# A change to a kernel

A Trainium2 kernel in Tile for eight cores. Each change is traced through the code before it is run; then its result is given, and at the end why.

## The inputs

From the reference program:

~~~python
kernel_name = 'mk_macaron_d1_jaxref_r4_713f3a'
~~~

The reference program's inputs, by name, type and shape, before any split over the cores:

~~~text
L0_attn_x: bfloat16 [8, 512, 256]
L0_attn_Wqkv: bfloat16 [4, 768, 256]
L0_attn_bqkv: bfloat16 [4, 768]
L0_attn_Wo: bfloat16 [4, 256, 256]
L0_attn_bo: bfloat16 [4, 256]
L0_ffn_Wc: bfloat16 [256, 32, 4]
L0_ffn_bc: bfloat16 [32, 4]
L0_ffn_W1: bfloat16 [32, 4, 256, 32]
L0_ffn_b1: bfloat16 [32, 4, 32]
L0_ffn_W2: bfloat16 [32, 4, 256, 32]
L0_ffn_b2: bfloat16 [32, 4, 256]
~~~

## The kernel

This version passes the check below.

~~~python
from contextlib import ExitStack
from concourse import mybir
from concourse.masks import make_identity
from concourse.libnrt import PhysicalAddress, logical_to_physical_core_id
from concourse.replica_groups import get_dma_mask_from_physical
CH = ("core_a", "core_b", "hbm")
BF = mybir.dt.bfloat16
F32 = mybir.dt.float32
ALU = mybir.AluOpType
ACTF = mybir.ActivationFunctionType
AX = mybir.AxisListType
ENG = mybir.EngineType
def input_shard_spec():
    return {
        "L0_attn_x": (CH, None, None),
        "L0_ffn_W1": (CH, None, None, None),
        "L0_ffn_W2": (CH, None, None, None),
        "L0_attn_Wqkv": (("core_a", "core_b"), "hbm", None),
        "L0_attn_Wo": (("core_a", "core_b"), "hbm", None),
    }
def kernel(tc, ins, outs):
    nc = tc.nc
    x = ins["L0_attn_x"]
    out = outs[0]
    with (
        tc.sbuf_pool(name="per", bufs=1) as per,
        tc.sbuf_pool(name="wk", bufs=2) as wk,
        tc.psum_pool(name="ps", bufs=1) as ps,
    ):
        turn = {"A": 0, "B": 0}
        ring = {"A": ("S", "T"), "B": ("Q", "C", "K", "C")}
        nbuf = {"S": 2, "T": 2, "C": 2, "Q": 1, "K": 1}
        def bank(tag, dt=F32, shape=None):
            shape = shape or ([128, 512] if dt == F32 else [128, 1024])
            if tag in turn:
                r = ring[tag]
                t = r[turn[tag] % len(r)]
                turn[tag] += 1
                tag = t
            return ps.tile(shape, dt, name="bk" + tag, tag=tag, bufs=nbuf[tag])
        pid = nc.sync.partition_id()
        w1s = per.tile([128, 16, 64], BF, name="w1s")
        xb = per.tile([128, 4, 256], BF, name="xb")
        wc = per.tile([128, 2, 128], BF, name="wc")
        w2s = per.tile([128, 4, 8, 32], BF, name="w2s")
        tieL = per.tile([128, 128], BF, name="tieL")
        was = per.tile([128, 4, 256], BF, name="was")
        b1 = per.tile([128, 128], BF, name="b1")
        b2 = per.tile([128, 256], BF, name="b2")
        bqkv = per.tile([128, 768], BF, name="bqkv")
        bo = per.tile([128, 256], BF, name="bo")
        nc.vector.memset(tieL[:], 0.0)
        nc.vector.memset(tieL[0:3, :], 1.0)
        nc.vector.memset(bqkv[:], 0.0)
        with tc.manual_schedule(engines={ENG.SP, ENG.Activation}):
            nc.sync.dma_start(out=w1s[:], in_=ins["L0_ffn_W1"][:, :, :, :].rearrange("e s (p h) f -> p (e s) (h f)", h=2))
            nc.scalar.dma_start(out=xb[:], in_=x[0].rearrange("(k p) d -> p k d", p=128))
            nc.sync.dma_start(out=wc[:], in_=ins["L0_ffn_Wc"][:, :, :].rearrange("(h p) e s -> p h (e s)", p=128))
            nc.scalar.dma_start(out=w2s[:].rearrange("p e q f -> p e (q f)"), in_=ins["L0_ffn_W2"][:, :, :, :].rearrange("e s (p q) f -> (s p) e (q f)", q=8))
            nc.sync.dma_start(out=tieL[0:1, :], in_=ins["L0_ffn_bc"][:, :].rearrange("e s -> (e s)").unsqueeze(0))
            nc.sync.dma_start(out=bqkv[0:4, :], in_=ins["L0_attn_bqkv"][:, :])
            nc.sync.dma_start(out=b1[:], in_=ins["L0_ffn_b1"][:, :, :].rearrange("e s f -> e (s f)").unsqueeze(0).to_broadcast([4, 32, 128]))
            nc.sync.dma_start(out=b2[:], in_=ins["L0_ffn_b2"][:, :, :].rearrange("e s d -> (e s) d"))
        order = tc.manual_schedule(engines={ENG.PE, ENG.DVE, ENG.Activation, ENG.Pool})
        order.__enter__()
        W1 = per.tile([128, 8, 1024], BF, name="W1")
        W2 = [per.tile([128, 8, 512], BF, name=f"W2{h}") for h in range(2)]
        WQ = per.tile([128, 8, 768], BF, name="WQ")
        WO = per.tile([128, 8, 256], BF, name="WO")
        ident = per.tile([128, 128], BF, name="ident")
        warm = per.tile([1, 1], F32, name="warm")
        nc.vector.memset(warm[:], 0.0)
        nc.scalar.activation(warm[:], warm[:], ACTF.Exp)
        mhalf = per.tile([128, 2], F32, name="mhalf")
        nc.vector.memset(mhalf[:], -0.5)
        tieF = per.tile([3, 32], F32, name="tieF")
        tieV = per.tile([3, 32], F32, name="tieV")
        tieH = per.tile([3, 32], BF, name="tieH")
        tieR = per.tile([128, 32], BF, name="tieR")
        masks = per.tile([128, 2], F32, name="masks")
        auxm = per.tile([128, 2], F32, name="auxm")
        ablk = per.tile([128, 32, 4, 16], BF, name="ablk")
        dmask = per.tile([128, 64], BF, name="dmask")
        bvD = per.tile([128, 2, 4, 128], BF, name="bvD")
        b2p = per.tile([128, 256], BF, name="b2p")
        bop = per.tile([128, 256], F32, name="bop")
        x1r = per.tile([128, 4, 256], F32, name="x1r")
        mpads = [per.tile([128, 2, 272], BF, name=f"mpad{j}") for j in range(4)]
        vps = [per.tile([128, 16, 17], BF, name=f"vp{j}") for j in range(4)]
        x1 = per.tile([128, 4, 256], F32, name="x1")
        x2 = per.tile([128, 4, 256], F32, name="x2")
        x1h = per.tile([128, 4, 256], BF, name="x1h")
        x1l = per.tile([128, 4, 256], BF, name="x1l")
        bof = per.tile([128, 256], F32, name="bof")
        ident2 = per.tile([128, 128], BF, name="ident2")
        xaT = per.tile([128, 2, 4, 128], BF, name="xaT")
        oTs = [per.tile([128, 2, 128], BF, name=f"oT{i}") for i in range(3)]
        oTp = per.tile([128, 2, 128, 4], BF, name="oTp")
        yTs = per.tile([128, 2, 128, 4], BF, name="yTs")
        ym = [per.tile([128, 256], BF, name=f"ym{j}") for j in range(4)]
        ys = [per.tile([128, 8, 256], BF, name=f"ys{j}") for j in range(4)]
        lns = {}
        def ln_t(v, k):
            st = wk.tile([128, 6], F32, name="st", tag="st", bufs=4)
            nc.vector.bn_stats(st[:], v)
            lns["t", k] = st
        def ln_pair(k, eps=1e-5):
            mv = wk.tile([128, 2, 2], F32, name="mvp", tag="mvp", bufs=2)
            for j in range(2):
                nc.vector.bn_aggr(mv[:, j], lns["t", k + j][:])
            ve = wk.tile([128, 2], F32, name="vep", tag="vep", bufs=2)
            nc.vector.tensor_scalar(ve[:], mv[:, :, 1], eps, None, ALU.add)
            rs = wk.tile([128, 2], F32, name="rsp", tag="rsp", bufs=2)
            nc.gpsimd.tensor_tensor(rs[:], ve[:], mhalf[:], ALU.pow)
            for j in range(2):
                lns["m", k + j], lns["r", k + j] = mv[:, j], rs[:, j:j + 1]
        def ln_a(v, o, k):
            nm = wk.tile([128, 1], F32, name="nm", tag="nm", bufs=4)
            nc.vector.scalar_tensor_tensor(nm[:], lns["m", k][:, 0:1], -1.0, lns["r", k], ALU.mult, ALU.mult)
            nc.scalar.activation(o, v, ACTF.Identity, bias=nm[:], scale=lns["r", k])
        def ln_p(v, o, k):
            nc.vector.tensor_scalar(o, v, lns["m", k][:, 0:1], lns["r", k], ALU.subtract, ALU.mult)
        def transposed(xn, k):
            pt = bank("S", BF, [128, 2, 128])
            for h in range(2):
                nc.tensor.transpose(pt[:, h, :], xn[:, k, h * 128:(h + 1) * 128], ident[:])
            return pt
        xn1 = wk.tile([128, 4, 256], BF, name="xn", tag="xn")
        make_identity(nc, ident[:])
        nc.gpsimd.iota(tieF[:], pattern=[[1, 32]], base=0, channel_multiplier=0, allow_small_or_imprecise_dtypes=True)
        nc.vector.memset(dmask[:], 0.0)
        for s in range(4):
            nc.vector.memset(dmask[32 * s:32 * s + 32, 16 * s:16 * s + 16], 1.0)
        nc.vector.tensor_scalar(ident2[:], ident[:], 2.0, None, ALU.mult)
        nc.vector.tensor_scalar(tieV[:], tieF[:], 1e-6 / 31.0, None, ALU.mult)
        nc.vector.tensor_copy(tieH[:], tieV[:])
        nc.vector.memset(tieR[:], 0.0)
        nc.vector.tensor_sub(tieR[0:3, :], tieV[:], tieH[:])
        nc.vector.tensor_copy(tieR[0:2, :], tieH[0:2, :])
        nc.vector.memset(tieR[0:1, :], 1.0)
        idv = ident[:].rearrange("p (r q c) -> p q r c", r=4, q=2)
        for q in range(2):
            nc.vector.tensor_reduce(masks[:, q:q + 1], idv[:, q], AX.XY, ALU.add)
            nc.vector.tensor_reduce(auxm[:, q:q + 1], idv[:, 1 - q, :, 0:1], AX.XY, ALU.add)
        for b in (1, 3):
            nc.gpsimd.memset(ablk[:, 8 * b:8 * b + 8], 0.0)
        w1m = per.tile([128, 4, 2, 4, 32], BF, name="w1m")
        nc.vector.tensor_copy(w1m[:].rearrange("p e h s f -> p e s h f"),
                              w1s[:].rearrange("p (e s) (h f) -> p e s h f", s=4, h=2))
        W1v = W1[:].rearrange("p r (e h q) -> p (r e) h q", e=4, h=2)
        WQv = WQ[:].rearrange("p r (c h q) -> p r c h q", c=3, h=2)
        WOv = WO[:].rearrange("p r (h q) -> p r h q", h=2)
        stack = ExitStack()
        cc = stack.enter_context(tc.collective(replica_groups=[list(range(8))],
                                               shared_outs=[W1[:], W2[0][:], W2[1][:], WQ[:], WO[:]], sems=5))
        def send(j, dst, src):
            inc = cc.remote_dma_broadcast_einops(dst[:], src, remote_sem=cc.sems[j], repeat="R p f -> S p R f")
            return lambda: cc.wait_inc(cc.sems[j], inc, acquire=[dst[:]])
        arrive = send(0, W1, w1m[:].rearrange("p a b c d -> p (a b c d)"))
        arrive()
        w2m = [per.tile([128, 4, 128], BF, name=f"w2m{h}") for h in range(2)]
        def flip_w2(h):
            nc.vector.transpose(out=w2m[h][:], in_=w2s[:, :, 4 * h:4 * h + 4, :].rearrange("p e q f -> p e (q f)"))
        ln_t(xb[:, 0, :], 0)
        ln_t(xb[:, 1, :], 1)
        ln_pair(0)
        ln_t(xb[:, 2, :], 2)
        ln_t(xb[:, 3, :], 3)
        ln_p(xb[:, 0, :], xn1[:, 0, :], 0)
        ln_pair(2)
        ln_p(xb[:, 1, :], xn1[:, 1, :], 1)
        flip_w2(0)
        ln_p(xb[:, 2, :], xn1[:, 2, :], 2)
        ln_p(xb[:, 3, :], xn1[:, 3, :], 3)
        flip_w2(1)
        def send_w2():
            waits = [send(1 + h, W2[h], w2m[h][:].rearrange("p a b -> p (a b)")) for h in range(2)]
            for w in waits:
                w()
            late = [(was[:, 0:3, :], ins["L0_attn_Wqkv"][0].rearrange("(c p) d -> p c d", p=128), was[0:1, 0, 0:1]),
                    (was[:, 3, :], ins["L0_attn_Wo"][0], was[0:1, 3, 0:1]),
                    (bo[:], ins["L0_attn_bo"][:, :].unsqueeze(0).to_broadcast([32, 4, 256]), bo[0:1, 0:1])]
            for d, i, t in late:
                nc.gpsimd.memset(t, 0.0)
            for d, i, t in late:
                nc.sync.dma_start(out=d, in_=i)
            nc.gpsimd.memset(bvD[:], 0.0)
            nc.gpsimd.tensor_copy(b2p[:].rearrange("p (c b) -> p b c", c=8), b2[:].rearrange("p (b c) -> p b c", c=8))
            for j in range(4):
                nc.gpsimd.memset(mpads[j][:], 0.0)
                nc.gpsimd.memset(vps[j][:], 1.0)
            nc.gpsimd.memset(oTp[:], 0.0)
            nc.gpsimd.memset(yTs[:], 0.0)
        def bias_constants():
            pb = bank("A", BF, [128, 2, 4])
            for j in range(2):
                nc.tensor.transpose(pb[:, j, :], bqkv[0:4, (4 + j) * 128:(5 + j) * 128], ident[0:4, 0:4])
            for i in range(4):
                nc.vector.tensor_copy(bvD[:, :, i, i::4], pb[:, 0:2, i:i + 1].to_broadcast([128, 2, 32]))
        def send_wa():
            nc.gpsimd.tensor_scalar(bo[:], bo[:], 0.25, 0.0, ALU.mult, ALU.add)
            pt = bank("A", BF)
            for c in range(4):
                for h in range(2):
                    nc.tensor.transpose(pt[:, (c * 2 + h) * 128:(c * 2 + h + 1) * 128],
                                        was[:, c, h * 128:(h + 1) * 128], ident[:])
            waits = []
            quarter = lambda o, i: nc.scalar.activation(o, i, ACTF.Identity, scale=0.25)
            for j, dst, a, b, copy in ((3, WQ, 0, 768, nc.vector.tensor_copy), (4, WO, 768, 1024, quarter)):
                wam = per.tile([128, b - a], BF, name=f"wam{j}")
                copy(wam[:], pt[:, a:b])
                waits.append(send(j, dst, wam[:]))
            for w in waits:
                w()
            stack.close()
        def fill(tag, n, cold=False):
            b = bank(tag)
            for _ in range(n):
                nc.tensor.matmul(b[:], ident[:], (bqkv[:, 0:512] if cold else W1[:, 0, 0:512]), start=True, stop=True)
        def ffn(src, dst, xn, pre=None, post=None):
            permT = wk.tile([128, 512], BF, name="permT", tag="permT")
            perm = wk.tile([128, 4, 128], BF, name="perm", tag="perm")
            G = wk.tile([128, 2, 128, 16], BF, name="G", tag="G", bufs=1)
            wb, gb, xnT, ib = {}, {}, {}, {}
            def turn(k):
                wb[k] = bank("C" if pre and k > 1 else "AB"[k // 2])
                pt = wb[k][:, 0:128].bitcast(BF)
                for h in range(2):
                    nc.tensor.transpose(pt[:, h * 128:(h + 1) * 128], xn[:, k, h * 128:(h + 1) * 128], ident[:])
                nc.tensor.matmul(wb[k][:, 128:256].rearrange("p (n t) -> p n t", t=32), tieL[:],
                                 tieR[:].unsqueeze(1).to_broadcast([128, 4, 32]), start=True, stop=False)
                xnT[k] = wk.tile([128, 2, 128], BF, name="xnT", tag="xnT", bufs=4)
                nc.scalar.copy(xnT[k][:].rearrange("p h t -> p (h t)"), pt)
            def logits(k):
                lg = wb[k][:, 128:256].rearrange("p (n t) -> p n t", t=32)
                for h in range(2):
                    nc.tensor.matmul(lg, wc[:, h, :], xnT[k][:, h, :], start=False, stop=(h == 1))
            def pick(*ks):
                mx = {k: wk.tile([128, 4], F32, name="mx", tag="mx", bufs=4) for k in ks}
                lg = {k: wb[k][:, 128:256].rearrange("p (n t) -> p n t", t=32) for k in ks}
                for k in ks:
                    nc.vector.tensor_reduce(mx[k][:], lg[k], AX.X, ALU.max)
                for k in ks:
                    nc.vector.tensor_tensor(permT[:, 128 * k:128 * k + 128].rearrange("p (n t) -> p n t", t=32), lg[k],
                                            mx[k][:].unsqueeze(2).to_broadcast([128, 4, 32]), ALU.is_equal)
            def choose(k):
                pp = wb[k][:, 256:320].bitcast(BF)
                nc.tensor.transpose(pp, permT[:, k * 128:(k + 1) * 128], ident[:])
                nc.scalar.copy(perm[:, k, :], pp)
            def gather_start(a, fills=0):
                if a not in gb:
                    gb[a] = [bank("AB"[a], shape=[128, 2, 2, 128]) for _ in range(4)]
                for _ in range(fills):
                    nc.tensor.matmul(gb[a][0][:].rearrange("p a b c -> p (a b c)"), ident[:], W1[:, 0, 0:512], start=True, stop=True)
            def gather(a):
                gather_start(a)
                for i in range(2):
                    k = 2 * a + i
                    for h in range(2):
                        for j in range(4):
                            nc.tensor.matmul(gb[a][j][:, i, h, :], xn[32 * j:32 * j + 32, k, h::2],
                                             perm[32 * j:32 * j + 32, k, :], start=True, stop=True)
            def spread(a, js=range(4)):
                for j in js:
                    o = G[:, :, :, 8 * a + j:8 * a + 8:4].rearrange("p h e k -> p k h e")
                    if j % 2:
                        nc.scalar.copy(o, gb[a][j][:])
                    else:
                        nc.vector.tensor_copy(o, gb[a][j][:])
            def bias():
                for b in range(4):
                    ib[b] = bank("A")
                    r = slice(32 * b, 32 * b + 32)
                    nc.tensor.matmul(ib[b][:], b1[r], ident[r, 40 * b:40 * b + 8].unsqueeze(2).to_broadcast([32, 8, 64]),
                                     start=True, stop=False)
            def inner(b):
                for e8 in range(8):
                    e = 8 * b + e8
                    for h in range(2):
                        nc.tensor.matmul(ib[b][:, e8 * 64:(e8 + 1) * 64], W1v[:, e, h, :],
                                         G[:, h, 4 * e:4 * e + 4, :].rearrange("p s n -> p (s n)"),
                                         start=False, stop=(h == 1 and e8 == 7))
                if b % 2:
                    iv = ib[b][:].rearrange("p (e s n) -> p e s n", e=8, s=4)
                    for s in range(4):
                        nc.scalar.activation(ablk[32 * s:32 * s + 32, 8 * b:8 * b + 8, s, :],
                                             iv[32 * s:32 * s + 32, :, s, :], ACTF.Relu)
                else:
                    nc.vector.scalar_tensor_tensor(ablk[:, 8 * b:8 * b + 8].rearrange("p e s n -> p e (s n)"),
                                                   ib[b][:].rearrange("p (e q) -> p e q", e=8), 0.0,
                                                   dmask[:].unsqueeze(1).to_broadcast([128, 8, 64]), ALU.max, ALU.mult)
            rpT = [wk.tile([128, 16, 128], BF, name=f"rpT{h}", tag=f"rpT{h}", bufs=1) for h in range(2)]
            rp, sb = {}, {}
            def outer(b, h, scalar, halves=False):
                rb = bank("A" if b > 1 else "B")
                for e8 in range(8):
                    e = 8 * b + e8
                    nc.tensor.matmul(rb[:, e8 * 64:(e8 + 1) * 64], W2[h][:, e // 4, (e % 4) * 128:(e % 4) * 128 + 128],
                                     ablk[:, e].rearrange("p s n -> p (s n)"), start=True, stop=True)
                f = nc.scalar.copy if scalar else nc.vector.tensor_copy
                o = rpT[h][:, :, 32 * b:32 * b + 32].rearrange("p n e -> p e n")
                i = rb[:].rearrange("p (e n) -> p e n", n=16)
                if not halves:
                    f(o, i)
                    return
                f(o[:, :, 0:8], i[:, :, 0:8])
                return lambda: f(o[:, :, 8:16], i[:, :, 8:16])
            def back(k, hs=(0, 1), tag=None):
                if k not in rp:
                    rp[k] = wk.tile([128, 4, 256], BF, name="rp", tag="rp", bufs=4)
                for h in hs:
                    tb = bank(tag or "AB"[k // 2], BF, [128, 512])
                    for j in range(4):
                        nc.tensor.transpose(tb[:, j * 128:(j + 1) * 128], rpT[h][:, 4 * k + j, :], ident[:])
                    scalar = k % 2 if len(hs) == 1 else h
                    cp = nc.scalar.copy if scalar else nc.vector.tensor_copy
                    cp(rp[k][:, :, 128 * h:128 * h + 128], tb[:].rearrange("p (j c) -> p j c", j=4))
            def scatter(k):
                sb[k] = bank("BBAA"[k] if pre else "TQCC"[k], shape=[128, 256])
                if not pre:
                    nc.tensor.matmul(sb[k][:].rearrange("p (c b) -> p c b", c=8), ident2[:], src[:, k, :].rearrange("p (b c) -> p c b", c=8),
                                     start=True, stop=False)
                nc.tensor.matmul(sb[k][:], permT[:, 128 * k:128 * k + 128], b2p[:], start=bool(pre), stop=False)
                for j in range(4):
                    n = 4 * k + j
                    nc.tensor.matmul(sb[k][32 * j:32 * j + 32, :], permT[:, 32 * n:32 * n + 32], rp[k][:, j, :],
                                     start=False, stop=True)
            def add(k):
                nc.vector.scalar_tensor_tensor(dst(k).rearrange("p (b c) -> p b c", c=8), sb[k][:].rearrange("p (c b) -> p b c", c=8), 0.5,
                                               src[:, k, :].rearrange("p (b c) -> p b c", c=8), ALU.mult, ALU.add)
            if pre:
                us, keep, refill = pre
                for k in range(2):
                    ln_t(us[k], k)
                keep(0)
                ln_pair(0)
                for k in range(2, 4):
                    ln_t(us[k], k)
                keep(1)
                ln_pair(2)
                for k in range(2):
                    ln_p(src[:, k, :], xn[:, k, :], k)
                    turn(k)
                for k in range(2, 4):
                    ln_p(src[:, k, :], xn[:, k, :], k)
                logits(0)
                logits(1)
                pick(0, 1)
                turn(2)
                turn(3)
                refill(1)
                choose(0)
                logits(2)
                choose(1)
                logits(3)
                pick(2, 3)
                gather(0)
                gather_start(1, 1)
                choose(2)
                choose(3)
                spread(0)
                gather_start(1, 1)
                gather(1)
                spread(1)
                bias()
                for b in range(4):
                    inner(b)
                rest = []
                for b in range(4):
                    for h in range(2):
                        rest.append(outer(b, h, h, b > 0))
                back(0, tag="B")
                for f in rest[2:4]:
                    f()
                scatter(0)
                add(0)
                for f in rest[4:6]:
                    f()
                back(1, tag="B")
                for f in rest[6:8]:
                    f()
                scatter(1)
                add(1)
                for k in (2, 3):
                    back(k)
                    scatter(k)
                    add(k)
                return
            turn(0)
            turn(1)
            fill("K", 2, True)
            logits(0)
            logits(1)
            pick(0, 1)
            turn(2)
            turn(3)
            fill("K", 2, True)
            choose(0)
            choose(1)
            logits(2)
            logits(3)
            pick(2, 3)
            send_w2()
            gather(0)
            choose(2)
            choose(3)
            spread(0)
            gather(1)
            spread(1)
            bias()
            for b in range(4):
                inner(b)
            bias_constants()
            for b in range(4):
                outer(b, 0, b % 2)
            for k in range(4):
                back(k, (0,))
            send_wa()
            for b in range(4):
                outer(b, 1, 1 - b % 2)
            for k in range(2):
                back(k, (1,))
            scatter(0)
            for k in range(2, 4):
                back(k, (1,))
            scatter(1)
            post(0, sb)
            for k in range(2, 4):
                scatter(k)
            post(2, sb)
        xna = wk.tile([128, 4, 256], BF, name="xn", tag="xn")
        def natural(v):
            return v.rearrange("p (b c) -> p b c", c=8)
        def keep1(k, sb):
            nc.scalar.activation(natural(x1[:, k, :]), sb[k][:].rearrange("p (c b) -> p b c", c=8), ACTF.Identity, scale=0.5)
        late = []
        def before_attention(k0, sb):
            for k in (k0, k0 + 1):
                ln_t(sb[k][:], k)
            ln_pair(k0, 4e-5)
            if k0 == 0:
                keep1(0, sb)
                keep1(1, sb)
                return
            fill("K", 4)
            def turn_a(m, copy):
                pt = transposed(xna, m)
                copy(xaT[:, :, :, 32 * m:32 * m + 32].rearrange("p h i m -> p h m i"),
                     pt[:].rearrange("p h (m i) -> p h m i", i=4))
                if m == 0:
                    fill("K", 1)
            def norm_a(k, f):
                f(sb[k][:].rearrange("p (c b) -> p b c", c=8), natural(xna[:, k, :]), k)
            norm_a(1, ln_a)
            norm_a(0, ln_p)
            turn_a(0, nc.scalar.copy)
            norm_a(3, ln_a)
            norm_a(2, ln_p)
            turn_a(1, nc.vector.tensor_copy)
            turn_a(2, nc.vector.tensor_copy)
            turn_a(3, nc.scalar.copy)
            late.extend(lambda k=k: keep1(k, sb) for k in (2, 3))
        ffn(xb, None, xn1, post=before_attention)
        def split(k):
            v = slice(k, k + 2)
            nc.gpsimd.tensor_copy(x1h[:, v], x1[:, v])
            nc.gpsimd.tensor_tensor(x1r[:, v], x1[:, v], x1h[:, v], ALU.subtract)
        split(0)
        qkb, vbs, q0s, kxs, q2s, pTs, obs, s1, s2, mts, os_, kps = ({} for _ in range(12))
        def kq(i):
            if i:
                b = bank("Q", shape=[128, 4, 128])
                qk = [b[:, g, :] for g in range(4)]
            else:
                b = [bank("T", shape=[128, 2, 128]) for _ in range(2)]
                qk = [b[g // 2][:, g % 2, :] for g in range(4)]
            for g in range(4):
                if g < 2:
                    nc.tensor.matmul(qk[g], bqkv[:, g * 128:(g + 1) * 128], ident[:, i:i + 1].to_broadcast([128, 128]),
                                     start=True, stop=False)
                for h in range(2):
                    nc.tensor.matmul(qk[g], WQv[:, 2 * i + g // 3, g % 3, h, :], xaT[:, h, i, :],
                                     start=(g >= 2 and h == 0), stop=(h == 1))
            qkb[i] = b
        def kq_out(i):
            qk = qkb[i]
            q0 = wk.tile([128, 2, 2, 128], BF, name="q0", tag="q0", bufs=4)
            kx = wk.tile([128, 2, 2, 128], BF, name="kx", tag="kx", bufs=4)
            q0s[i], kxs[i] = q0, kx
            if i == 0:
                kp = wk.tile([128, 2, 128], BF, name="kp", tag="kp", bufs=1)
                nc.scalar.copy(kp[:], qk[1][:])
                kps[0] = kp[:]
                for u in range(2):
                    nc.gpsimd.tensor_scalar(kx[:, u], kps[0], masks[:, u:u + 1], auxm[:, u:u + 1], ALU.mult, ALU.add)
                    nc.vector.tensor_scalar(q0[:, u], qk[0][:], masks[:, u:u + 1], None, ALU.mult)
                return
            c = wk.tile([128, 4, 128], BF, name="qkc", tag="qkc", bufs=4)
            nc.scalar.copy(c[:], qk[:])
            kps[i] = c[:, 2:4]
            for u in range(2):
                if i == 1:
                    nc.vector.tensor_scalar(q0[:, u], c[:, 0:2], masks[:, u:u + 1], None, ALU.mult)
                else:
                    nc.gpsimd.tensor_scalar(q0[:, u], c[:, 0:2], masks[:, u:u + 1], 0.0, ALU.mult, ALU.add)
                nc.gpsimd.tensor_scalar(kx[:, u], c[:, 2:4], masks[:, u:u + 1], auxm[:, u:u + 1], ALU.mult, ALU.add)
        def val(i, fills=0):
            b = bank("K")
            vbs[i] = b[:, 0:256]
            for _ in range(fills):
                nc.tensor.matmul(b[:], ident[:], W1[:, 0, 0:512], start=True, stop=True)
            for h in range(2):
                nc.tensor.matmul(vbs[i].rearrange("p (c e) -> p c e", c=2), xaT[:, h, i, :], WQv[:, 2 * i + 1, 1:3, h, :],
                                 start=(h == 0), stop=(h == 1))
        def bias_row(cs):
            if 0 in cs:
                vbs["b"] = bank("K", shape=[128, 256])
            b = vbs["b"]
            for c in cs:
                for h in range(2):
                    nc.tensor.matmul(b[:].rearrange("p (c e) -> p c e", c=2), bvD[:, h, c, :], WOv[:, 2 * c:2 * c + 2, h, :],
                                     start=(c == 0 and h == 0), stop=(c == 3 and h == 1))
            if 3 in cs:
                nc.scalar.copy(bof[:], b[:])
        def val_out(i):
            nc.scalar.copy(vps[i][:, :, 0:16], vbs[i].rearrange("p (h e) -> p h e", e=16))
        def scores(f, w, g, v, tag="T", mid=None):
            one, two = [], []
            if 0 <= f < 4:
                s1[f, w] = [bank("S") for _ in range(2)]
                one = [(s1[f, w][r], 2 * w + r, q0s[f], kps[f].unsqueeze(1).to_broadcast([128, 2, 2, 128])) for r in range(2)]
            if 0 <= g < 4:
                s2[g, v] = [bank(tag) for _ in range(2)]
                two = [(s2[g, v][r], 2 * v + r, kxs[g], q2s[g]) for r in range(2)]
            for n, jobs in enumerate(list(zip(one, two)) if one and two else [[j] for j in one] if mid else [one + two]):
                if n and mid:
                    mid()
                for b in range(2):
                    for u in range(2):
                        sl = (b * 2 + u) * 128
                        for sb, r, lhs, rhs in jobs:
                            p = slice(32 * r, 32 * r + 32)
                            nc.tensor.matmul(sb[:, sl:sl + 128], lhs[p, u, b, :], rhs[p, u, b, :], start=True, stop=True)
        def first_out(i, w, r2):
            r = 2 * w + r2
            nc.vector.tensor_reduce(mpads[i][:, :, 32 * r + 16:32 * r + 16 + 129:128].rearrange("p u b -> p b u"),
                                    s1[i, w][r2][:].rearrange("p (b u k) -> p b u k", b=2, u=2), AX.X, ALU.max, negate=True)
        def shift_start(i, fills=0):
            b = bank("C")
            for _ in range(fills):
                nc.tensor.matmul(b[:], ident[:], W1[:, 0, 0:512], start=True, stop=True)
            mts[i] = b[:, 0:256].bitcast(BF)
        def shift(i):
            if i not in mts:
                shift_start(i)
            for u in range(2):
                for b in range(2):
                    nc.tensor.transpose(mts[i][:, (u * 2 + b) * 128:(u * 2 + b + 1) * 128],
                                        mpads[i][:, u, 16 * u + b * 128:16 * u + b * 128 + 128], ident[:])
        def shift_out(i):
            q2 = wk.tile([128, 2, 2, 128], BF, name="q2", tag="q2")
            nc.vector.tensor_tensor(q2[:].rearrange("p u b t -> p (u b t)"), mts[i], q0s[i][:].rearrange("p u b t -> p (u b t)"), ALU.add)
            q2s[i] = q2
        def second_out(i, w):
            for r2 in range(2):
                pT = wk.tile([128, 512], BF, name="pT", tag="pT", bufs=16)
                nc.scalar.activation(pT[:], s2[i, w][r2][:], ACTF.Exp, scale=0.25)
                pTs[i, 2 * w + r2] = pT
        def weigh_start(i, tag="C", fills=0):
            b = bank(tag)
            for _ in range(fills):
                nc.tensor.matmul(b[:], ident[:], W1[:, 0, 0:512], start=True, stop=True)
            obs[i] = b[:, 0:272].rearrange("p (h e) -> p h e", e=17)
        def weigh(i, w, tag="C"):
            if i not in obs or (i == 3 and w):
                weigh_start(i, tag)
            for r in (2 * w, 2 * w + 1):
                for b in range(2):
                    for u in range(2):
                        sl = (b * 2 + u) * 128
                        hd = 8 * b + 2 * r + u
                        nc.tensor.matmul(obs[i][:, hd, :], pTs[i, r][:, sl:sl + 128], vps[i][:, hd, :], start=True, stop=True)
        def weigh_out(i):
            ob = obs[i]
            rc = wk.tile([128, 16], F32, name="rc", tag="rc")
            nc.vector.reciprocal(rc[:], ob[:, :, 16])
            o = wk.tile([128, 16, 16], BF, name="o", tag="o")
            nc.vector.tensor_tensor(o[:], ob[:, :, 0:16], rc[:].unsqueeze(2).to_broadcast([128, 16, 16]), ALU.mult)
            os_[i] = o
        def weigh_half(w):
            ob = obs[3].rearrange("p (b w x) e -> p b w x e", b=2, w=2)[:, :, w]
            rc = wk.tile([128, 2, 4], F32, name="rch", tag="rch")
            nc.vector.reciprocal(rc[:], ob[:, :, :, 16])
            if w == 0:
                os_[3] = wk.tile([128, 16, 16], BF, name="o", tag="o")
            nc.vector.tensor_tensor(os_[3][:].rearrange("p (b w x) e -> p b w x e", b=2, w=2)[:, :, w], ob[:, :, :, 0:16],
                                    rc[:].unsqueeze(3).to_broadcast([128, 2, 4, 16]), ALU.mult)
        def turn_o(i, tag="C"):
            ot = bank(tag, BF, [128, 2, 128])
            for h in range(2):
                nc.tensor.transpose(ot[:, h, :], os_[i][:, 8 * h:8 * h + 8, :].rearrange("p a b -> p (a b)"), ident[:])
            nc.scalar.copy(oTp[:, :, :, 3] if i == 3 else oTs[i][:], ot[:])
        ubs = []
        ubanks = []
        def project_start(t):
            b = bank(t, shape=[128, 2, 256])
            ubs.extend(b[:, j, :] for j in range(2))
            ubanks.append(b)
        def warm_up(n):
            for _ in range(n):
                nc.tensor.matmul(ubanks[-1][:].rearrange("p a b -> p (a b)"), ident[:], W1[:, 0, 0:512], start=True, stop=True)
        def project_more(u, parts):
            b = ubanks[u]
            for p in parts:
                nc.tensor.matmul(b[:], ident[:], (x1h, x1l)[p][:, 2 * u:2 * u + 2], start=(p == 0), stop=False)
        def project(i, tag, copy, fills=0):
            b = bank(tag)
            for _ in range(fills):
                nc.tensor.matmul(b[:], ident[:], W1[:, 0, 0:512], start=True, stop=True)
            z = b[:, 0:256].rearrange("p (c m) -> p c m", c=2)
            for c in range(2):
                for h in range(2):
                    nc.tensor.matmul(z[:, c, :], WOv[:, 2 * i + c, h, :], oTs[i][:, h, :], start=(h == 0), stop=(h == 1))
            copy(yTs[:, :, :, i], z)
        def unpermute(ks):
            for k in ks:
                for c in range(2):
                    nc.tensor.matmul(ubs[k][:, 128 * c:128 * c + 128],
                                     yTs[:, c, 32 * k:32 * k + 32, :].rearrange("p a b -> p (a b)"), ident[:],
                                     start=False, stop=(c == 1 and k % 2 == 1))
        def project_last(ks):
            for k in ks:
                for h in range(2):
                    nc.tensor.matmul(ubs[k].rearrange("p (c e) -> p c e", c=2),
                                     oTp[:, h, 32 * k:32 * k + 32, :].rearrange("p a b -> p (a b)"),
                                     WOv[:, 6:8, h, :], start=False, stop=False)
        def at(f, i, *a):
            if 0 <= i < 4:
                f(i, *a)
        kq(0)
        kq_out(0)
        for f in late:
            f()
        kq(1)
        scores(0, 0, 9, 1)
        first_out(0, 0, 0)
        first_out(0, 0, 1)
        kq_out(1)
        val(0)
        val_out(0)
        bias_row((0, 1))
        scores(0, 1, 9, 0)
        kq(2)
        first_out(0, 1, 0)
        first_out(0, 1, 1)
        kq_out(2)
        for f in range(1, 4):
            scores(f, 0, f - 2, 1)
            first_out(f, 0, 0)
            shift(f - 1)
            shift_out(f - 1)
            first_out(f, 0, 1)
            at(second_out, f - 2, 1)
            if f == 1:
                kq(3)
                split(2)
            if f == 2:
                val(1)
                val_out(1)
                project_start("Q")
            if f == 3:
                val(3)
                val_out(3)
            scores(f, 1, f - 1, 0, mid=(lambda: project_more(0, (f - 2,))) if f > 1 else None)
            if f == 2:
                val(2)
            first_out(f, 1, 0)
            first_out(f, 1, 1)
            second_out(f - 1, 0)
            if f == 1:
                kq_out(3)
                bias_row((2, 3))
                nc.gpsimd.tensor_tensor(bop[:], bof[:], bo[:], ALU.add)
                for k in range(4):
                    nc.gpsimd.tensor_tensor(x1l[:, k], x1r[:, k], bop[:], ALU.add)
            if f == 2:
                val_out(2)
        for w in range(2):
            weigh(0, w, "K")
        shift_start(3, 1)
        scores(9, 0, 2, 1)
        second_out(2, 1)
        shift(3)
        weigh_out(0)
        shift_out(3)
        weigh_start(1, "C", 2)
        scores(9, 0, 3, 0, "S")
        second_out(3, 0)
        weigh(1, 0)
        weigh(1, 1)
        weigh_out(1)
        scores(9, 0, 3, 1)
        second_out(3, 1)
        weigh(2, 0)
        weigh(2, 1)
        weigh_out(2)
        turn_o(0)
        turn_o(1, "S")
        weigh(3, 0, "S")
        weigh_half(0)
        project_start("K")
        project_more(1, (0,))
        weigh(3, 1, "T")
        weigh_half(1)
        turn_o(2)
        project(0, "S", nc.vector.tensor_copy)
        project(1, "T", nc.scalar.copy)
        turn_o(3)
        project(2, "C", nc.vector.tensor_copy)
        project_more(1, (1,))
        project_last((0, 1))
        unpermute((0, 1))
        project_last((2, 3))
        unpermute((2, 3))
        idle = bank("S")
        def refill(n):
            for _ in range(n):
                nc.tensor.matmul(idle[:], ident[:], W1[:, 0, 0:512], start=True, stop=True)
        refill(6)
        def keep(j):
            nc.scalar.activation(x2[:, 2 * j:2 * j + 2], ubanks[j][:], ACTF.Identity)
        ov = out[:, :, :].rearrange("r (k p) d -> p r k d", p=128)
        with tc.collective(replica_groups=[list(range(8))], shared_outs=[t[:] for t in ys], sems=4) as cc:
            xn2 = wk.tile([128, 4, 256], BF, name="xn", tag="xn")
            ffn(x2, lambda k: ym[k][:], xn2, pre=(ubs, keep, refill))
            order.__exit__(None, None, None)
            cc.wait_entry_barrier(synchronizes=[t[:] for t in ys])
            for j in range(4):
                for arm in tc.SwitchCoreId([ENG.Pool], n=128):
                    rank = arm.logical % 8
                    phys = [logical_to_physical_core_id(arm.logical - rank + r, arm.node_id_4) for r in range(8)]
                    mask = [get_dma_mask_from_physical(p, phys[0]) for p in phys]
                    if rank:
                        pa = PhysicalAddress.from_phys(phys[0])
                        cc.remote_dma(ys[j][:, rank, :], ym[j][:], remote_sem=cc.sems[j], pid=pa.pnc, routing_id=pa.rid,
                                      dma_engine_mask=mask[rank])
                    else:
                        cc.wait_inc(cc.sems[j], sum(m.bit_count() for m in mask[1:]), acquire=[ys[j][:]])
            with tc.If(pid == 0):
                for j in range(4):
                    nc.sync.dma_start(out=ov[:, 0, j, :], in_=ym[j][:])
                    nc.sync.dma_start(out=ov[:, 1:8, j, :], in_=ys[j][:, 1:8, :])
~~~

## The check

Each version is built for the chip and then run in the instruction-level simulator with its race detector on. The run must end, and the outputs must be finite and agree with the reference within bounds. A version can fail by a data race, a semaphore race, a deadlock, NaN or inf, wrong values, a read of memory that it has not written, or a refusal by the build. The simulator fills memory that was never written with NaN and refuses most reads of bytes that still belong to an earlier tile. Tile gives a tile its slot at its first write; tiles of one tag take their slots in the order in which the code first writes them, while other ready work may be reordered; a deadlock over slots is found when the kernel is built.

## Change 1, to the kernel above

~~~diff
--- before.py
+++ after.py
@@ -158,6 +158,10 @@
             return lambda: cc.wait_inc(cc.sems[j], inc, acquire=[dst[:]])
         arrive = send(0, W1, w1m[:].rearrange("p a b c d -> p (a b c d)"))
         arrive()
+        for d, i, t in [(was[:, 0:3, :], ins["L0_attn_Wqkv"][0].rearrange("(c p) d -> p c d", p=128), was[0:1, 0, 0:1]),
+                        (was[:, 3, :], ins["L0_attn_Wo"][0], was[0:1, 3, 0:1])]:
+            nc.gpsimd.memset(t, 0.0)
+            nc.sync.dma_start(out=d, in_=i)
         w2m = [per.tile([128, 4, 128], BF, name=f"w2m{h}") for h in range(2)]
         def flip_w2(h):
             nc.vector.transpose(out=w2m[h][:], in_=w2s[:, :, 4 * h:4 * h + 4, :].rearrange("p e q f -> p e (q f)"))
@@ -177,13 +181,8 @@
             waits = [send(1 + h, W2[h], w2m[h][:].rearrange("p a b -> p (a b)")) for h in range(2)]
             for w in waits:
                 w()
-            late = [(was[:, 0:3, :], ins["L0_attn_Wqkv"][0].rearrange("(c p) d -> p c d", p=128), was[0:1, 0, 0:1]),
-                    (was[:, 3, :], ins["L0_attn_Wo"][0], was[0:1, 3, 0:1]),
-                    (bo[:], ins["L0_attn_bo"][:, :].unsqueeze(0).to_broadcast([32, 4, 256]), bo[0:1, 0:1])]
-            for d, i, t in late:
-                nc.gpsimd.memset(t, 0.0)
-            for d, i, t in late:
-                nc.sync.dma_start(out=d, in_=i)
+            nc.gpsimd.memset(bo[0:1, 0:1], 0.0)
+            nc.sync.dma_start(out=bo[:], in_=ins["L0_attn_bo"][:, :].unsqueeze(0).to_broadcast([32, 4, 256]))
             nc.gpsimd.memset(bvD[:], 0.0)
             nc.gpsimd.tensor_copy(b2p[:].rearrange("p (c b) -> p b c", c=8), b2[:].rearrange("p (b c) -> p b c", c=8))
             for j in range(4):
@@ -198,8 +197,7 @@
             for i in range(4):
                 nc.vector.tensor_copy(bvD[:, :, i, i::4], pb[:, 0:2, i:i + 1].to_broadcast([128, 2, 32]))
         def send_wa():
-            nc.gpsimd.tensor_scalar(bo[:], bo[:], 0.25, 0.0, ALU.mult, ALU.add)
-            pt = bank("A", BF)
+            pt = bank("B", BF)
             for c in range(4):
                 for h in range(2):
                     nc.tensor.transpose(pt[:, (c * 2 + h) * 128:(c * 2 + h + 1) * 128],
@@ -213,6 +211,7 @@
             for w in waits:
                 w()
             stack.close()
+            nc.gpsimd.tensor_scalar(bo[:], bo[:], 0.25, 0.0, ALU.mult, ALU.add)
         def fill(tag, n, cold=False):
             b = bank(tag)
             for _ in range(n):
@@ -408,26 +407,24 @@
             gather(1)
             spread(1)
             bias()
+            send_wa()
             for b in range(4):
                 inner(b)
-            bias_constants()
             for b in range(4):
                 outer(b, 0, b % 2)
-            for k in range(4):
-                back(k, (0,))
-            send_wa()
             for b in range(4):
                 outer(b, 1, 1 - b % 2)
-            for k in range(2):
-                back(k, (1,))
+            back(0, tag="A")
+            back(1, tag="A")
             scatter(0)
-            for k in range(2, 4):
-                back(k, (1,))
+            back(2, tag="A")
             scatter(1)
             post(0, sb)
-            for k in range(2, 4):
-                scatter(k)
+            back(3, tag="A")
+            scatter(2)
+            scatter(3)
             post(2, sb)
+            bias_constants()
         xna = wk.tile([128, 4, 256], BF, name="xn", tag="xn")
         def natural(v):
             return v.rearrange("p (b c) -> p b c", c=8)
~~~

### Trace

1. The diff, hunk by hunk.
 - After `arrive()`: the Wqkv and Wo loads into `was` move up, each with its one-element gpsimd memset before the `nc.sync` DMA.
 - `send_w2`: only `bo` keeps its memset and load there.
 - `send_wa`: `pt = bank("A", BF)` becomes `bank("B", BF)`, and the scaling of `bo` moves after `stack.close()`.
 - First `ffn`: `send_wa()` moves up to follow `bias()`. `back(k, (0,))` and `back(k, (1,))` become `back(k, tag="A")` with both halves. `bias_constants()` moves to the end.
 - Touched: SBUF tiles `was`, `bo`, `bvD`; PSUM tags S, T, C, Q, K through the two rings; collective semaphores 3 and 4.

2. Who writes `was` before its first read? The memset writes one element, then the sync DMA overwrites the region, so Tile sees WAW and orders the pair. The two DMAs cover chunks 0 to 2 and chunk 3. `send_wa` transposes `was[:, c, ...]` for c = 0..3, so every byte has a writer in the code before it. No DMA touches PSUM and the Pool memsets are in SBUF, so the operands are legal.

3. Is `bo` still right? Its load is in `send_w2`, which runs after `pick(2, 3)`. The multiplication by 0.25 follows inside `send_wa`, still once and still long before `bop = bof + bo`. That closes on the order of the lines.

4. `bvD` is memset in `send_w2`. `bias_constants` then writes the stride-4 columns, and `bias_row` reads them in attention. `bias_constants()` is now called after `post(2, sb)` but still before `kq(0)`, so producer precedes consumer. `pb` takes one A bank there.

5. Does every half of `rpT` exist when `back(0, tag="A")` runs? Both `outer(b, 0, ...)` and `outer(b, 1, ...)` loops finish first. With `hs=(0, 1)`, `rp[k]` gets both 128-column halves before `scatter(k)`. The values look complete.

6. First-`ffn` slots, ring A = (S, T), ring B = (Q, C, K, C).
 - A: turns 0, 1 are `wb[0]`, `wb[1]` (S, T); 2 to 5 are `gb[0]`; 6 to 9 are `ib`.
 - B: turns 0, 1 are `wb[2]`, `wb[3]` (Q, C); 2 to 5 are `gb[1]` (K, C, Q, C); turn 6 is `pt`, which lands on K. K's last user is `gb[1][0]`, read by `spread(1)`, already written, so `pt` gets its slot.
 - `outer(.., 0)`: b = 0 and 1 take B turns 7 (C) and 8 (Q), b = 2 and 3 take A turns 10 and 11. `outer(.., 1)`: B turns 9 (C) and 10 (K), A turns 12 and 13.
 - `back` 0 to 3 take A turns 14 to 21. `scatter(0)` holds one T slot until `post(2)`; the T tiles of `back(2)` and `back(3)` cycle through the other. `sb[1]` in Q, `sb[2]` and `sb[3]` in C: the earlier users have all been read out.
 - `pb` is A turn 22, S, after the `transposed` tiles in S are copied out.
 No cycle appears in the first `ffn`.

7. The counters in `turn` outlive the first `ffn`, so does the second start at the same ring positions? Before the change:
 - A: 2 + 4 + 4 + 1 (`pb`) + 2 + 2 (`back` 0, 1) + 1 (`pt`) + 2 + 2 = 20, next is S.
 - B: 2 + 4 + 2 + 2 (`back` 2, 3) + 2 + 2 = 14, and 14 % 4 = 2, next is K.
 After it:
 - A: 2 + 4 + 4 + 4 + 8 + 1 = 23, next is T.
 - B: 2 + 4 + 1 + 2 + 2 = 11, and 11 % 4 = 3, next is C.
 Attention names its tags directly (`"S"`, `"T"`, `"C"`, `"Q"`, `"K"`), so it does not move either counter. The phases of the second `ffn` have shifted.

8. Ring A in the second `ffn`. `idle` holds one S slot until `refill(1)`. `wb[0]` is T, `wb[1]` is S in the other slot. `gb[0]` is then T, S, T, S (turns 25 to 28). The first T is the free slot; the first S comes from `idle`, whose last use `refill(1)` is earlier; the later T and S need `wb[0]` and `wb[1]`, last touched by `choose(0)` and `choose(1)`, also earlier. This ring closes.

9. Ring B in the second `ffn`. `wb[k] = bank("C" if pre and k > 1 else "AB"[k // 2])` puts `wb[2]` and `wb[3]` both on tag C, and `nbuf` gives C two slots. `turn(2)` and `turn(3)` write them, so C is full. The order after that is `pick(2, 3)`, `gather(0)`, `gather_start(1, 1)`, `choose(2)`, `choose(3)`.
 `gather_start(1, 1)` finds no `gb[1]` and takes four `bank("B")` tiles at turns 11 to 14: C, Q, C, K. With `fills = 1` it at once writes `gb[1][0]` with a matmul. That is a third live C tile.

10. Can a C slot be freed before that matmul? `wb[2]` is still needed by `choose(2)`: `pp = wb[k][:, 256:320].bitcast(BF)` is written by a PE transpose and read by `nc.scalar.copy`. `wb[3]` is needed likewise by `choose(3)`. Both come later on PE than the fill. `order = tc.manual_schedule(engines={ENG.PE, ...})` is still open here (`order.__exit__` comes after this `ffn`), so PE keeps the written order. The fill waits for a release of `wb[2]` or `wb[3]`, and each release waits for a transpose queued behind the fill on PE.
 Before the change turn 14 made `gb[1][0]` K. That slot held `ubanks[1]`, whose readers `ln_t` and `keep(1)` come earlier, so nothing cycled.

11. The remaining place is the wait order of the early `send_wa`. Its waits for semaphores 3 and 4 follow its own sends, on all eight cores alike, and `stack.close()` comes after them. Nothing there crosses the waits for semaphores 1 and 2 in `send_w2`. It closes.

12. Weighing: the data paths of the moved loads, `bo`, `bvD` and `rpT` hold up. The slot cycle on tag C holds on every schedule, since the PE order is fixed and two C tiles stay live. It depends on ring counts 11 and 14, both added up above. A deadlock over slots shows at build time, ahead of any value check. The forecast is a deadlock at the first fill of `gather_start(1, 1)` in the second `ffn`.

Verdict before the run: it deadlocks (chance of passing: 4 in 100).

### Result

The version deadlocked.

~~~text
concourse.bass_interp.DeadlockException: Deadlock detected!
Tile bkC_1308 (needed by I-1312, InstMatmult from kernel.py::253) is waiting for a slot of tag 'C' of pool 'ps' (bufs=2); all of that tag's slots are held by bkC_1261, bkC_1267.
If the tiles on a line above must be live at the same time, raise bufs= for their tag or give some of them another tag.
Core 0, ins I-1313, InstMatmult from kernel.py::247 deadlocked waiting for instruction I-1312, InstMatmult from kernel.py::253 to start in instruction I-1313
Core 0, ins I-1314, InstTensorCopy from kernel.py::248 deadlocked waiting for instruction I-1313, InstMatmult from kernel.py::247 to complete in instruction I-1314
Core 0, ins I-1315, InstMatmult from kernel.py::247 deadlocked waiting for instruction I-1313, InstMatmult from kernel.py::247 to start in instruction I-1315
Core 0, ins I-1316, InstTensorCopy from kernel.py::248 deadlocked waiting for instruction I-1315, InstMatmult from kernel.py::247 to complete in instruction I-1316
Core 0, ins I-1316, InstTensorCopy from kernel.py::248 deadlocked waiting for instruction I-1314, InstTensorCopy from kernel.py::248 to start in instruction I-1316
Core 0, ins I-1318, InstTensorCopy from kernel.py::266 deadlocked waiting for instruction I-1316, InstTensorCopy from kernel.py::248 to start in instruction I-1318
Core 0, ins I-1320, InstTensorCopy from kernel.py::266 deadlocked waiting for instruction I-1318, InstTensorCopy from kernel.py::266 to start in instruction I-1320
Core 0, ins I-1321, InstMatmult from kernel.py::253 deadlocked waiting for instruction I-1312, InstMatmult from kernel.py::253 to start in instruction I-1321
Core 0, ins I-1321, InstMatmult from kernel.py::253 deadlocked waiting for instruction I-1315, InstMatmult from kernel.py::247 to start in instruction I-1321
Core 0, ins I-1322, InstMatmult from kernel.py::260 deadlocked waiting for instruction I-1314, Ins
~~~

## Trying a fix

Steps 9 and 10 found this fault: `bkC_1308` is `gb[1][0]` at B turn 11, the held `bkC_1261` and `bkC_1267` are `wb[2]` and `wb[3]`, and I-1313 is the `choose(2)` transpose behind fill I-1312. The second `ffn` must start ring B off tag C.

~~~diff
--- before.py
+++ after.py
@@ -720,4 +720,5 @@
         project_last((2, 3))
         unpermute((2, 3))
+        turn.update(A=0, B=2)
         idle = bank("S")
         def refill(n):
~~~

Setting the counters to 0 and 2 gives the second `ffn` the phases of the passing kernel: ring A starts at S, ring B at K, so `gb[1][0]` takes the slot of `ubanks[1]`, read earlier by `ln_t` and `keep(1)`. Later turns repeat the passing sequence. Nothing in the first `ffn` or attention changes. The remaining risk is a fault of the moved `send_wa` or `bias_constants` that the deadlock hid; the recount shows no such fault. Chance of passing: 88 in 100.

The patched version passed the check.

The run confirms that the second `ffn` closes over its slots, and that the first `ffn` with the moved `send_wa` and `bias_constants` passes; the patched version was not run on a chip. The patch cures the fault, adds no order beyond the slots' own and gives up no part of the change. From the printed ring, `B=0` would also avoid C by putting `gb[1][0]` on Q; that follows from the count.

## Why change 1 failed

A tile needs a slot of its tag at its first write, and when each of them is held by a tile that still has a use later on the same ordered engine, no order of the other engines frees one. Here that use is the PE transpose in `choose`; the last use, `nc.scalar.copy`, waits for it. The rule comes from the message and from the two slots that `nbuf` gives C. Before the change the lines were protected only by the phase: 14 turns of ring B put the first bank of `gb[1]` on K.

On a chip. The build stops while the instructions are being ordered, so no program exists and nothing reaches a chip.

The trace in hindsight. The forecast was right. Step 7 decided it by asking whether the counters outlive the first `ffn`; steps 9 and 10 then placed the cycle. The totals hold when recounted: A 20 and B 14 before, A 23 and B 11 after. The patched version keeps the moved loads and the early `send_wa`, and its pass bears out steps 2 to 6 and step 11 as far as the simulator goes. No second fault showed.

To carry over. When a change adds or removes `bank` calls under a rotating tag counter that later code shares, recount the counter at each later user, and check that a bank written early there does not land on a tag whose slots are all held by tiles that cannot be released until after that write.
